# A change to a kernel

A Trainium2 kernel in raw Bass. Each change is traced through the code before it is run; then its result is given, and at the end why.

## The inputs

From the reference program:

~~~python
kernel_name = 'mk_metaformer_d1_conv_nchw256_r4_6d8907'
~~~

The reference program's inputs, by name, type and shape:

~~~text
x: float32 [32, 64, 56, 56]
L0_conv_move1_bias: float32 [64]
L0_conv_w3: float32 [64, 64, 3, 3]
L0_conv_bn1_gamma: float32 [64]
L0_conv_bn1_beta: float32 [64]
L0_conv_bn1_mean: float32 [64]
L0_conv_bn1_var: float32 [64]
L0_conv_prelu1_move: float32 [64]
L0_conv_prelu1_slope: float32 [64]
L0_conv_prelu1_bias: float32 [64]
L0_conv_move2_bias: float32 [64]
L0_conv_w_pw: float32 [64, 64, 1, 1]
L0_conv_bn2_gamma: float32 [64]
L0_conv_bn2_beta: float32 [64]
L0_conv_bn2_mean: float32 [64]
L0_conv_bn2_var: float32 [64]
L0_conv_prelu2_move: float32 [64]
L0_conv_prelu2_slope: float32 [64]
L0_conv_prelu2_bias: float32 [64]
L0_ffn_gate_w: float32 [64, 8]
L0_ffn_gate_b: float32 [8]
L0_ffn_w1: float32 [8, 64, 256]
L0_ffn_b1: float32 [8, 256]
L0_ffn_w2: float32 [8, 256, 64]
L0_ffn_b2: float32 [8, 64]
~~~

## The kernel

This version passes the check below. Parts that the changes do not touch are left out, as marked.

~~~python
import concourse.bass as bass
from concourse import mybir
from contextlib import ExitStack
def metaformer_kernel(nc, x, move1, w3, g1, be1, mu1, va1, pm1, ps1, pb1, move2, w_pw,
                      g2, be2, mu2, va2, pm2, ps2, pb2, gate_w, gate_b, w1, b1, w2, b2, out):
    fp32, bf16 = mybir.dt.float32, mybir.dt.bfloat16
    i32, u32 = mybir.dt.int32, mybir.dt.uint32
    ALU, ACT, AX = mybir.AluOpType, mybir.ActivationFunctionType, mybir.AxisListType
    ds = bass.ds
    IMAGES, C, H, W = x.shape
    E, _, F = w1.shape
    HW = H * W
    PAIRS = IMAGES // 2
    P = 2 * C
    TOKENS = IMAGES * HW
    CAPACITY = -(-5 * TOKENS // (4 * E))
    CHUNK_ROWS = 8
    NCH = H // CHUNK_ROWS
    CW = CHUNK_ROWS * W
    TILES = -(-HW // P)
    LAST = HW - (TILES - 1) * P
    SLOTS = 2 * TILES
    assert 2 * LAST == P
    GROUP = 4
    RGROUP = 3
    NG = -(-TILES // RGROUP)
    ME = 2 * E
    GW = P + 2 * E
    HP, WP = H + 2, W + 2
    TAPS = 9
    XBUF, ZBUF = 4, 3
    GATE, TOKEN, KIND = C, C + 1, C + 2
    UNIT = C + 3
    PLACE = 4
    WIDE = 3 * C
    SUPER = 256
    SUB = SUPER // P
    TP = TOKENS // 2
    GROUPS = E * (E + 1) // 2
    group_at = [e * (2 * E + 1 - e) // 2 for e in range(E + 1)]
    NSUP = (TP + GROUPS * (SUPER - 1)) // SUPER
    BLOCKS0 = (HW + GROUPS * (SUPER - 1)) // SUPER
    BLOCKS1 = -(-HW // SUPER)
    BLOCKS = BLOCKS0 + BLOCKS1 * (PAIRS - 1)
    PACK = 1 << (HW + SUPER).bit_length()
    MID = 128
    assert NSUP - MID <= 256 and PACK * NSUP < 1 << 24
    HC = F // C
    KT = F // P
    WCOLS = F + 2 * KT * C + 2 * KT + 1
    W2_AT, B1_AT, B2_AT = F, F + 2 * KT * C, F + 2 * KT * C + 2 * KT
    RING = 8
    STRIDE = 12
    LOAD_AT, STORE_AFTER, ADD_AT, LAG = 63, 19, 62, 13
    GROUPS_AT = (5, 6, 7, 8, 9, 10, 11)
    SIDE = 2 * STRIDE
    ROUNDS = 7
# ... lines 58 to 60 left out
    PIECES = (13, 12)
    assert sum(PIECES) == TILES and PIECES[0] * GROUPS + GROUPS <= 512
    FILL_ROW, OPEN_ROW = 32, 64
    KROWS = OPEN_ROW + 1
    piece_at = [sum(PIECES[:q]) for q in range(len(PIECES))]
    NPIECE = len(PIECES)
    EPS_C, EPS_T, EPS_BN = 1e-6, 1e-5, 1e-5
    LIMIT = 10000.0
    last_chunk = [min(((min((g + 1) * RGROUP * P, HW)) - 1) // CW, NCH - 1) for g in range(NG)]
    group_tiles = [list(range(g * RGROUP, min((g + 1) * RGROUP, TILES))) for g in range(NG)]
    assert group_tiles[-1] == [TILES - 1]
    scatters = [len(tiles) for tiles in group_tiles]
    group_slot = [min(c + 2, NCH + 1) for c in last_chunk]
    NROWS = BLOCKS * SUPER
    SPARE = RING * SUB * P + 1
    rows = nc.dram_tensor("pairs_by_group", (PLACE * (NROWS + 1), UNIT), fp32).ap()
    row_pairs = rows[PLACE:, :].rearrange("(r u) w -> r (u w)", u=PLACE)[:, 0:2 * UNIT]
    done = nc.dram_tensor("results_by_pair", (PLACE * (SPARE + TP), C), fp32).ap()
    done_pairs = done[PLACE * SPARE:, :].rearrange("(t u) c -> t (u c)", u=PLACE)[:, 0:P]
    wtab = nc.dram_tensor("weights_by_group", (GROUPS, P, WCOLS), fp32).ap()
    x2d = nc.dram_tensor("block_output", (PAIRS, P, HW), fp32).ap()
    x_v = x.rearrange("(n i) c h w -> n (i c) (h w)", i=2)
    out_v = out.rearrange("(n i) c h w -> n (i c) (h w)", i=2)
    PJ = 28
    PP = HW // PJ
# ... lines 86 to 88 left out
    with ctx:
        def sb(name, shape, dt=fp32):
            return ctx.enter_context(nc.sbuf_tensor(name, shape, dt))
        def sem(name):
            return ctx.enter_context(nc.semaphore(name))
        taken = {}
        def part_of(t, p, *shape):
            n = 1
            for d in shape:
                n *= d
            at = taken.get(t.name, 0)
            taken[t.name] = at + n
            names = "abc"[:len(shape)]
            dims = {k: d for k, d in zip(names, shape)}
            return t[0:p, at:at + n].rearrange(f"p ({' '.join(names)}) -> p {' '.join(names)}", **dims)
        X = sb("X", [P, XBUF * HW])
        Z = sb("Z", [P, ZBUF * HW])
        S1 = sb("S1", [P, 2, HP, WP], bf16)
        X2 = sb("X2", [P, TILES * P])
        ROWS = sb("ROWS", [P, 2, TILES, 3 * UNIT])
        SQ = sb("SQ", [P, 2, CW])
        N1S = sb("N1", [P, 2 * CW])
        N2S = sb("N2", [P, 2 * CW])
        N1, N2 = (t[:].rearrange("p (k w) -> p k w", k=2) for t in (N1S, N2S))
        S2 = sb("S2", [P, 2, CW], bf16)
        VAR1 = sb("VAR1", [2 * NCH, CW])
        RA1 = sb("RA1", [2 * NCH, CW])
        RB1 = sb("RB1", [2 * NCH, CW])
        RSTD1 = sb("RSTD1", [2 * NCH, CW])
        SSQ = sb("SSQ", [P, 2, SLOTS])
        SQR = sb("SQR", [P, 2, RGROUP, P])
        LOGS = sb("LOGS", [P, 2, SLOTS, E])
        var2, r0, ra, rb, rst = (sb(n, [P, SLOTS]) for n in ("var2", "r0", "ra", "rb", "rst"))
        mx, imin, ssum, prob, posn = (
            sb(n, [P, SLOTS]) for n in ("mx", "imin", "ssum", "prob", "posn"))
        rowid, newid, part, own, smaller, larger, swapped, group = (
            sb(n, [P, TILES]) for n in ("rowid", "newid", "part", "own", "smaller", "larger", "swapped", "group"))
        rowi, parti, owni = (sb(n, [P, TILES], i32) for n in ("rowi", "parti", "owni"))
        onegroup = sb("onegroup", [P, TILES, GROUPS], bf16)
        rowsel2 = sb("rowsel2", [P, PIECES[0], GROUPS])
        onenew = sb("onenew", [P, TILES, GROUPS], bf16)
        tile_tot2 = sb("tile_tot2", [KROWS, GROUPS], bf16)
        fill, opened, grown, upto, jump, every = (
            sb(n, [P, GROUPS]) for n in ("fill", "opened", "grown", "upto", "jump", "every"))
        addi = sb("addi", [P, GROUPS], i32)
        newb = sb("newb", [P, GROUPS], bf16)
        used = sb("used", [P, 1])
        logit = sb("logit", [P, SLOTS, E])
        shifted = sb("shifted", [P, SLOTS, E])
        expo = sb("expo", [P, SLOTS, E])
        cand = logit
        rowsel = sb("rowsel", [P, SLOTS, E])
        onehot = sb("onehot", [P, SLOTS, E], bf16)
        tile_tot = sb("tile_tot", [SLOTS, E], bf16)
        idx = sb("idx", [P, 2, TILES], u32)
        base = sb("base", [P, E])
# ... lines 145 to 159 left out
        WB = sb("WB", [P, TAPS + 1, P], bf16)
        W3 = part_of(X2, P, C * TAPS)
        ABSW = part_of(X2, P, C * TAPS)
        SW = part_of(X2, P, TAPS + 1, P)
        WPW = sb("WPW", [P, C])
        ABSP = sb("ABSP", [P, C])
        PARAMS = ("va1", "va2", "g1", "g2", "be1", "be2", "mu1", "mu2",
                  "pm1", "pm2", "pb1", "pb2", "ps1", "ps2", "move1", "move2")
        NPAR = len(PARAMS)
        PROWS = NPAR + E * HC + E
        prow = sb("prow", [PROWS, P])
        par = sb("par", [P, PROWS])
        cst = sb("cst", [P, 32])
        biasrow = sb("biasrow", [KROWS, RGROUP, GW], bf16)
        RT = part_of(X, P, RING, SUB, 2 * UNIT)
        RTH = RT.rearrange("p r j (h w) -> p r j h w", h=2)
        XT = part_of(X, P, 2, SUPER)
        HB = part_of(X, P, 2, HC, SUPER)
        WR = part_of(X, P, RING, WCOLS)
        YS = part_of(X, P, 2, SUPER)
        Y2 = part_of(N1S, P, SUB, P)
        SGN = part_of(N1S, P, SUB, P)
        PAIRNO = sb("PAIRNO", [P, RING, SUB], u32)
        SPARES = sb("SPARES", [P, RING, SUB])
        FINITE = part_of(N1S, P, SUB, P).bitcast(i32)
        RES = part_of(X, P, RING, SUB, WIDE)
        PAD = sb("PAD", [P, 2, UNIT])
        BB = sb("BB", [P, GROUPS, 2 * KT + 1])
        RX = ROWS[:].rearrange("p a k r -> p (a k r)")
        kinds = part_of(N2S, 1, NSUP)
        bank = [ctx.enter_context(nc.psum_tensor(f"bank{n}", [P, 512], fp32)) for n in range(8)]
        CEN, VARP, CONV, PW, SPREAD, PRE = bank[0], bank[1], bank[2:4], bank[4], bank[5], bank[7]
        second = [g > 0 and group_slot[g] == group_slot[g - 1] for g in range(NG)]
        ROWP = [PRE if second[g] else bank[6] for g in range(NG)]
        TOT0, SUM0 = SLOTS * E, SLOTS * E + E
        TOT2, SUM2 = SUM0 + E, PIECES[0] * GROUPS
        s_param = sem("param_loaded")
        s_gate = sem("gate_loaded")
        s_w = sem("conv_weights_loaded")
        s_fill = sem("constants_filled")
        s_zero = sem("zeroed")
        s_absw = sem("abs_weights")
        s_sgn = sem("sign_weights")
        s_setp = sem("setup_products")
        s_setstep = sem("setup_step")
        s_setsd = sem("setup_sqrt")
        s_const = sem("channel_constants")
        s_x = [sem("x_even_loaded"), sem("x_odd_loaded")]
        s_cen = sem("centered")
        s_xc = sem("centered_copied")
        s_sq = sem("squared")
        s_vp = sem("variance_partial")
        s_v1 = sem("variance_read")
        s_sd1 = sem("rstd_guess_ready")
        s_nw = sem("newton_step")
        s_r1 = sem("rstd_ready")
        s_bc = sem("rstd_spread")
        s_xn = sem("normalized")
        s_s1 = sem("sign1_ready")
        s_cv = sem("conv_done")
        s_z1 = sem("sum1_ready")
        s_n1 = sem("negative1_ready")
        s_q1 = sem("prelu1_ready")
        s_s2 = sem("sign2_ready")
        s_pw = sem("pointwise_done")
        s_z2 = sem("sum2_ready")
        s_n2 = sem("negative2_ready")
        s_q2 = sem("prelu2_ready")
        s_gw = sem("gate_weights_ready")
        s_br = sem("bias_row_ready")
        s_x2 = sem("block_ready")
        s_tr = sem("rows_transposed")
        s_st = sem("row_stats_ready")
        s_lr = sem("logits_read")
        s_route = sem("route_step")
        s_rv = sem("row_variance")
        s_rs = sem("row_std")
        s_sh = sem("logits_shifted")
        s_ex = sem("exponentials")
        s_oh = sem("onehot_ready")
        s_tt = sem("tile_totals")
        s_of = sem("tile_offsets")
        s_pf = sem("prefix_ready")
        s_og = sem("group_onehot_ready")
        s_ng = sem("new_blocks_ready")
        s_nb = sem("new_blocks_selected")
        s_t2 = sem("group_tile_totals")
        s_t2c = sem("group_totals_copied")
        s_pq = sem("group_prefix_ready")
        s_pv = sem("group_prefix_read")
        s_x2s = [sem(f"block_stored_{j}") for j in range(NCH)]
        s_rr = sem("rows_routed")
        s_sl = sem("rows_scaled")
        s_rw = sem("rows_widened")
        s_sc = [[sem(f"scattered_{'even' if k == 0 else 'odd'}_{g}") for g in range(NG)] for k in range(2)]
        s_pad = sem("blocks_cleared")
        s_rt = [sem(f"super_rows_loaded_{k}") for k in range(RING)]
        s_bb = sem("expert_biases_ready")
        s_wtab = sem("weights_by_group_written")
# ... lines 259 to 278 left out
        FILLS = 26
        GATE_AT = 3 * P
        VAR_STEP = 3
        ROUTE_AT = (0, 0, 5, 7, 8, 11, 12, 14, 14, 14, 15, 17, 17, 18, 24, 24, 27, 31)
        SLICES = 5
        NROUTE = ROUTE_AT[-1]
        GSTEPS = 4
        def wait(eng, s, count):
            if isinstance(count, int) and count <= 0:
                return
            eng.wait_ge(s, count)
        def wait_apart(eng, s, count):
            wait(eng, s, count)
            if not isinstance(count, int):
                eng.sem_inc(s_past, 1)
        def super_tiles(eng, first, end, one):
            passes = (end - first) // RING
            if passes:
                with eng.Fori(0, passes) as n:
                    for u in range(RING):
                        one(n * RING + (first + u), (first + u) % RING)
            for k in range(first + passes * RING, end):
                one(k, k % RING)
        class Pair:
            def __init__(self, n, odd):
                self.n, self.odd = n, odd
            def x(self, c=0, width=HW):
                return ds((self.n % XBUF) * HW + c, width)
            def z(self, c=0, width=CW):
                return ds((self.n % ZBUF) * HW + c, width)
        def software_pipeline(eng, stage, constants=None):
            def run(i, odd):
                pick = lambda k: Pair(i + k, (odd + k) % 2)
                static = isinstance(i, int)
                ok = lambda k: not static or 0 <= i + k < PAIRS
                stage(*(pick(k) if ok(k) else None for k in (2, 1, 0, -1, -2)))
# ... lines 315 to 324 left out
        def hidden(q):
            return (bank[2][:, 0:SUPER], bank[3][:, 0:SUPER], bank[2][:, SUPER:2 * SUPER], bank[4][:, 0:SUPER])[q]
        def image_bank(odd, g):
            return bank[1] if (odd + g) % 2 == 0 else bank[6]
        def units(p):
            return ROWS[:, p.odd].rearrange("p k (u w) -> p k u w", w=UNIT)
        def T3(odd):
            w = PJ * P
            return Z[0:PP, odd * w:odd * w + w]
        def centered(c, alone):
            return SPREAD if alone and c % 2 else CEN
        WTAB_DMAS = E * (2 + 2 * KT) + 1
        INV, BIAS, ABSM, S_, OMS, OM1, NB1P = 0, 2, 4, 6, 8, 9, 11
        B1P, CA, SG2, B2P, NB2P, CB, TS, TA, TBB = 10, 12, 13, 14, 15, 16, 18, 20, 22
        col = lambda k, n=1: cst[:, k:k + n]
        prm = lambda name, n=1: par[:, PARAMS.index(name):PARAMS.index(name) + n]
        @block.gpsimd
        def _(pool):
            n = [0]
            def step(ins):
                n[0] += 1
                ins.then_inc(s_fill, 1)
            def fence():
                pool.wait_ge(s_fill, n[0])
# ... lines 349 to 400 left out
            def vector_clear(c, rou, old):
                if old and c == 0:
                    wait_apart(pool, s_rr, old.n + 1)
                if rou and c == 2:
                    wait_apart(pool, s_sh, rou.n + 1)
                if rou and c in (3, 5, 6):
                    wait_apart(pool, s_route, rou.n * NROUTE + ROUTE_AT[{3: 5, 5: 11, 6: 14}[c]])
                if rou and c == 4:
                    wait_apart(pool, s_sl, rou.n * SLICES + SLICES - 1)
            def add_block(p, j):
                wait_apart(pool, s_q2, p.n * NCH + j + 1)
                wait_apart(pool, s_x2s[j], p.n * 16)
                old = next(g for g in range(NG) if last_chunk[g] >= j and (g + 1) * RGROUP * P >= (j + 1) * CW
                           or g == NG - 1)
                wait(pool, s_tr, (p.n - 1) * NG + old + 1)
                pool.tensor_tensor(X2[:, j * CW:(j + 1) * CW], Z[:, p.z(j * CW)], X[:, p.x(j * CW, CW)],
                                   ALU.add).then_inc(s_x2, 1)
            def scatter_tiles(p, first, end):
                for k in range(first, end):
                    m = P if k < TILES - 1 else LAST
                    pool.indirect_dma_start(
                        rows, bass.IndirectOffsetOnAxis(ap=idx[0:m, p.odd, k:k + 1], axis=0),
                        ROWS[0:m, p.odd, k, :], None).then_inc(s_sc[p.odd][k // RGROUP], 16)
            def one_pass(con, rou, sca):
                for c in range(NCH):
                    late, j = (con, c - 1) if c else (rou, NCH - 1)
                    if sca and c:
                        if c == 1:
                            wait_apart(pool, s_rr, sca.n + 1)
                            wait_apart(pool, s_rw, sca.n + 1)
                            wait_apart(pool, s_pad, sca.n * 16 + 16)
                        scatter_tiles(sca, (c - 1) * TILES // (NCH - 1), c * TILES // (NCH - 1))
                    if late:
                        vector_clear(c, rou, sca)
                        add_block(late, j)
            def run(i, odd):
                pick = lambda k: Pair(i + k, (odd + k) % 2) if not isinstance(i, int) or 0 <= i + k < PAIRS else None
                one_pass(pick(0), pick(-1), pick(-2))
# ... lines 439 to 445 left out
            def scatter_super(k, u):
                wait_apart(pool, s_wide, k + 1)
                for j in range(SUB):
                    pool.indirect_dma_start(
                        done, bass.IndirectOffsetOnAxis(ap=PAIRNO[:, u, j:j + 1], axis=0),
                        RES[:, u, j, :], None,
                    ).then_inc(s_back[u], 16)
            super_tiles(pool, 0, NSUP, scatter_super)
        @block.sync
        def _(sp):
            def load(p):
                sp.dma_start(X[:, p.x()], x_v[ds(p.n, 1)].rearrange("a p m -> (a p) m")).then_inc(s_x[p.odd], 16)
# ... lines 458 to 467 left out
            def load_block(q, odd):
                if isinstance(q, int) and q == 0:
                    for j in range(NCH):
                        sp.wait_ge(s_x2s[j], 16 * PAIRS)
                sp.dma_start(RX[:, odd * HW:odd * HW + HW], x2d[ds(q, 1)].rearrange("a p m -> (a p) m")).then_inc(s_rx[odd], 16)
# ... lines 473 to 476 left out
            def clear_blocks(n):
                at, m = (n * BLOCKS1 + BLOCKS0 - BLOCKS1, BLOCKS1) if n else (0, BLOCKS0)
                wait(sp, s_pad, n * 16)
                sp.dma_start(row_pairs[at * SUPER:(at + m) * SUPER, :].rearrange("(b p) c -> p b c", p=P),
                             PAD[:].rearrange("p j c -> p (j c)").unsqueeze(1).to_broadcast([P, m * SUB, 2 * UNIT])
                             ).then_inc(s_pad, 16)
            def store_block(n, j):
                c = slice(j * CW, (j + 1) * CW)
                wait(sp, s_x2, n * NCH + j + 1)
                sp.dma_start(x2d[n, :, c], X2[:, c]).then_inc(s_x2s[j], 16)
            def group_weights(e):
                g, m = slice(group_at[e], group_at[e + 1]), E - e
                sp.dma_start(wtab[g, 0:C, 0:F], w1[e:e + 1].to_broadcast([m, C, F])).then_inc(s_wtab, 16)
                sp.dma_start(wtab[g, C:P, 0:F], w1[e:E]).then_inc(s_wtab, 16)
                for t in range(KT):
                    rest = w2[e:E, t * P:(t + 1) * P, :]
                    for h, part in ((0, rest[0:1].to_broadcast([m, P, C])), (1, rest)):
                        at = W2_AT + (h * KT + t) * C
                        sp.dma_start(wtab[g, :, at:at + C], part).then_inc(s_wtab, 16)
# ... lines 496 to 510 left out
            for k in range(2):
                for g in range(NG):
                    sp.wait_ge(s_sc[k][g], 16 * scatters[g] * (PAIRS // 2))
            first_rows = row_pairs[0:NSUP * SUPER, :].rearrange("(b r) c -> r c b", r=SUPER)
            sp.dma_start(kinds[:, :], first_rows[0, KIND:KIND + 1, :], allow_slow_non_contiguous=True).then_inc(s_kind, 16)
            def load_rows(k, u):
                sp.dma_start(RT[:, u], row_pairs[ds(k * SUPER, SUPER), :].rearrange("(p j) c -> p j c", j=SUB)).then_inc(s_rt[u], 16)
            def load_weights(k, u):
                group = sp.value_load(kinds[0:1, ds(k, 1)].bitcast(i32), min_val=0, max_val=GROUPS - 1)
                sp.dma_start(WR[:, u], wtab[ds(group, 1)].rearrange("a p w -> (a p) w")).then_inc(s_rt[u], 16)
            def super_tile(k, u):
                wait_apart(sp, s_res, k - RING + 1)
                load_rows(k, u)
                load_weights(k, u)
            def results_back(q, odd):
                last = LOAD_AT - LAG + odd * STRIDE
                for u in range(RING):
                    wait_apart(sp, s_back[u], (q - odd) * (SIDE * 16 * SUB // RING // 2) + ((last - u) // RING + 1) * (16 * SUB))
# ... lines 529 to 536 left out
            def load3(q, odd):
                results_back(q, odd)
                wait(sp, s_c3, NG3 * (q - 1))
                sp.dma_start(T3(odd).rearrange("p (j c) -> p j c", c=P), done_v[ds(q, 1)].rearrange("a p j c -> (a p) j c")).then_inc(s_in3[odd], 16)
            def reload(q, odd):
                wait(sp, s_out[odd], (q - odd) * 8)
                load_block(q, odd)
            def store3(q, odd):
                wait(sp, s_c3, NG3 * (q + 1))
                sp.dma_start(out_v[ds(q, 1)].rearrange("a p m -> (a p) m"),
                             RX[:, odd * HW:odd * HW + HW]).then_inc(s_out[odd], 16)
            def two_pairs(i, first=False):
                for r in range(SIDE):
                    k = LOAD_AT + r
                    super_tile(i * SIDE + k, k % RING)
                    for odd in range(2):
                        if r == odd * STRIDE:
                            load3(i * 2 + odd, odd)
                            if not first:
                                reload(i * 2 + odd, odd)
                        if (r - STORE_AFTER - odd * STRIDE) % SIDE == 0 and not (first and r < STORE_AFTER):
                            store3(i * 2 + odd if r >= STORE_AFTER + odd * STRIDE else i * 2 + odd - 2, odd)
# ... lines 559 to 567 left out
            for u in range(RING):
                sp.wait_ge(s_back[u], 16 * SUB * len(range(u, NSUP, RING)))
            load3(q + 1, 1)
            reload(q + 1, 1)
# ... lines 572 to 576 left out
        def _(pe):
            mm = nc.tensor.matmul
            pe.wait_ge(s_fill, FILLS)
            def parameters():
                pe.wait_ge(s_setstep, 1)
                nc.tensor.transpose(PRE[0:P, 0:PROWS], prow[:, :], ident[0:PROWS, 0:PROWS]).then_inc(s_setp, 1)
            def sign_weights():
                pe.wait_ge(s_gate, 48)
                mm(PW[:, GATE_AT:GATE_AT + E], center[:, :], gw2[:, :], start=True, stop=True)
                pe.wait_ge(s_sgn, 4)
                for t0 in range(0, TAPS + 1, GROUP):
                    bk = (CONV[0], CONV[1], PW)[t0 // GROUP]
                    for t in range(t0, min(t0 + GROUP, TAPS + 1)):
                        last = nc.tensor.transpose(bk[:, (t - t0) * P:(t - t0 + 1) * P], SW[:, t, :], ident[:, :])
                    last.then_inc(s_setp, 1)
            def bias_row():
                pe.wait_ge(s_gw, 1)
                mm(PRE[0:KROWS, 0:GW], col(CB).to_broadcast([P, KROWS]), row_weights[:, :],
                   start=True, stop=True).then_inc(s_setp, 1)
            def center_chunk(cen, c, alone):
                wait(pe, s_sq, cen.n * NCH + c - alone)
                mm(centered(c, alone)[:, 0:CW], center[:, :], X[:, cen.x(c * CW, CW)],
                   start=True, stop=True).then_inc(s_cen, 1)
                if alone and c == 3:
                    parameters()
                if alone and c == 4:
                    sign_weights()
                if alone and c == NCH - 1:
                    bias_row()
# ... lines 606 to 618 left out
            def one_pass(cen, nor, con, rou, old):
                alone = not (nor or con)
                for c in range(NCH):
# ... lines 622 to 647 left out
                    if for_rows:
                        for g in range(NG):
                            if group_slot[g] != rows_slot:
                                continue
                            wait(pe, s_x2, for_rows.n * NCH + last_chunk[g] + 1)
                            before = [b for b in range(g) if second[b] == second[g]]
                            if second[g] and not before:
                                wait(pe, s_pv, for_rows.n * NPIECE)
                            else:
                                wait(pe, s_st, for_rows.n * NG + (before[-1] + 1 if before else 0))
                            if g == 0 and isinstance(for_rows.n, int) and for_rows.n == 0:
                                pe.wait_ge(s_br, 1)
                            m = len(group_tiles[g])
                            mm(ROWP[g][:, 0:m * GW], ones[0:KROWS, :], biasrow[:, 0:m, :].rearrange("p k w -> p (k w)"),
                               start=True, stop=False)
                            for k in group_tiles[g]:
                                at = k % RGROUP * GW
                                last = mm(ROWP[g][:, at:at + GW], X2[:, k * P:(k + 1) * P],
                                          row_weights[:, :], start=False, stop=k == group_tiles[g][-1])
                            last.then_inc(s_tr, 1)
                    if rou and c == 5:
# ... lines 669 to 699 left out
            PT, YT, YB = bank[0], bank[5], bank[7]
# ... lines 701 to 739 left out
            def image_group(q, odd, g):
                if g == 0:
                    wait(pe, s_in3[odd], (q - odd) * 8 + 16)
                wait(pe, s_c3, q * NG3 + g - 1)
                for j in range(GROUP):
                    t = (g * GROUP + j) * P
                    last = nc.tensor.transpose(image_bank(odd, g)[:, j * PP:(j + 1) * PP], T3(odd)[:, t:t + P], ident[0:PP, 0:PP])
                last.then_inc(s_t3, 1)
            super_pass(2, 2)
            super_tiles(pe, 3, ADD_AT, super_pass)
            def two_pairs(i):
                for r in range(SIDE):
                    k = ADD_AT + r
                    super_pass(i * SIDE + k, k % RING)
                    if r % STRIDE in GROUPS_AT:
                        image_group(i * 2 + r // STRIDE, r // STRIDE, GROUPS_AT.index(r % STRIDE))
            two_pairs(0)
            with pe.Fori(0, ROUNDS - 1) as i_n:
# ... lines 758 to 767 left out
        def _(act):
            A = nc.scalar.activation
# ... lines 770 to 780 left out
            def one_pass(cen, nor, con, rou, old):
                for c in range(NCH):
# ... lines 783 to 788 left out
                    if cen:
                        act.wait_ge(s_cen, cen.n * NCH + c + 1)
                        wait_apart(act, s_x2, (cen.n - ZBUF) * NCH + c + 1)
                        src = centered(c, not (nor or con))[:, 0:CW]
                        A(Z[:, cen.z(c * CW)], src, ACT.Copy).then_inc(s_xc, 1)
                        wait(act, s_vp, cen.n * NCH + c - 1)
                        A(SQ[:, (cen.odd + c) % 2, :], src, ACT.Square).then_inc(s_sq, 1)
                        if not (nor or con) and c == 2:
                            act.wait_ge(s_setstep, VAR_STEP)
                            A(col(TS, 2), col(TA, 2), ACT.Abs_reciprocal_sqrt).then_inc(s_setsd, 1)
                    if nor and c == 0:
                        wait_apart(act, s_sd1, nor.n + 1)
                        A(RB1[:, :], RA1[:, :], ACT.Square).then_inc(s_nw, 1)
                    if con:
                        wait_apart(act, s_z1, con.n * NCH + c + 1)
# ... lines 804 to 816 left out
                    if rou and c == 2:
                        act.wait_ge(s_rv, rou.n + 1)
                        A(r0[:, :], var2[:, :], ACT.Abs_reciprocal_sqrt).then_inc(s_rs, 1)
                    if rou and c == 3:
                        act.wait_ge(s_sh, rou.n + 1)
                        A(expo[:], shifted[:], ACT.Exp).then_inc(s_ex, 1)
                    if rou and c == 6:
                        wait(act, s_sl, (rou.n + 1) * SLICES)
                        A(units(rou)[:, :, 2, 0:C], units(rou)[:, :, 0, 0:C], ACT.Copy).then_inc(s_rw, 1)
                    if for_rows:
                        r, odd = for_rows.n, for_rows.odd
                        for g in range(NG):
                            if group_slot[g] != rows_slot:
                                continue
                            wait(act, s_tr, r * NG + g + 1)
                            n = len(group_tiles[g])
                            src = ROWP[g][:, 0:n * GW].rearrange("p (k w) -> p k w", w=GW)
                            if g == 0:
                                wait_apart(act, s_lr, r - 1)
                            A(LOGS[:, odd].rearrange("p (h k) e -> p k h e", h=2)[:, g * RGROUP:g * RGROUP + n],
                              src[:, :, P:GW].rearrange("p k (h e) -> p k h e", h=2), ACT.Copy)
                            wait(act, s_sc[odd][g], (r - odd) * 8 * scatters[g])
                            A(units(for_rows)[:, g * RGROUP:g * RGROUP + n, 0:2, 0:C],
                              src[:, :, 0:P].rearrange("p k (h c) -> p k h c", h=2), ACT.Copy)
                            wait(act, s_st, r * NG + g - 1)
                            for i in range(n):
                                for h in range(2):
                                    k = h * TILES + group_tiles[g][i]
                                    m = P if k % TILES < TILES - 1 else LAST
                                    last = A(SQR[0:m, (odd * NG + g) % 2, i, h * C:h * C + C], src[0:m, i, h * C:h * C + C], ACT.Square,
                                             accum_out=SSQ[0:m, odd, k:k + 1])
                            last.then_inc(s_st, 1)
            software_pipeline(act, one_pass, s_const)
            PT, YT = bank[0], bank[5]
            def super_pass(k, ring, t=True, h=True, y=True, wide=True):
                if t:
                    b = (ring + 1) % 2
                    wait(act, s_pt, k + 2)
                    wait(act, s_h, HC * k)
                    A(XT[:, b, :], PT[:, 0:SUPER], ACT.Copy).then_inc(s_xt, 1)
                if h:
                    wait(act, s_y, k - 1)
                    for q in (1, 0, 2):
                        wait(act, s_h, HC * k + (2 if q == 1 else HC - 1))
                        at = B1_AT + q % 2 * KT + q // 2
                        last = A(HB[:, ring % 2, q, :], hidden(q), ACT.Relu, bias=WR[:, ring, at:at + 1])
                    last.then_inc(s_ha, 1)
                if wide:
                    u = (ring - 3) % RING
                    wait_apart(act, s_res, k - 2)
                    A(RES[:, u, :, P:WIDE], RES[:, u, :, 0:C], ACT.Copy).then_inc(s_wide, 1)
# ... lines 868 to 883 left out
        def _(dve):
            V = nc.vector
            n = [0]
            def step(ins):
                n[0] += 1
                ins.then_inc(s_setstep, 1)
                dve.wait_ge(s_setstep, n[0])
# ... lines 891 to 905 left out
            dve.wait_ge(s_absw, 2)
            step(V.tensor_reduce(col(ABSM), ABSW[:, :], AX.X, ALU.add))
            step(V.tensor_reduce(col(ABSM + 1), ABSP[:, :], AX.X, ALU.add))
            step(V.tensor_scalar(col(ABSM), col(ABSM), 1.0 / (C * TAPS), None, ALU.mult))
            step(V.tensor_scalar(col(ABSM + 1), col(ABSM + 1), 1.0 / C, None, ALU.mult))
# ... lines 911 to 935 left out
            for t0 in range(0, TAPS + 1, GROUP):
                t1 = min(t0 + GROUP, TAPS + 1)
                bk = (CONV[0], CONV[1], PW)[t0 // GROUP]
                step(V.tensor_copy(WB[:, t0:t1, :], bk[:, 0:(t1 - t0) * P].rearrange("p (t m) -> p t m", m=P)))
            V.memset(SSQ[:], 1.0).then_inc(s_const, 1)
            def part16(t):
                return t[0:KROWS].rearrange("p a b -> p (a b)")[:, 0:GW]
            high, middle = part16(onehot), part16(onenew)
            rest, low = part16(rowsel), part16(cand)
            dve.wait_ge(s_setp, 5)
            step(V.memset(biasrow[:], 0.0))
            step(V.tensor_copy(high, PRE[0:KROWS, 0:GW]))
            step(V.tensor_tensor(rest, PRE[0:KROWS, 0:GW], high, ALU.subtract))
            step(V.tensor_copy(middle, rest))
            step(V.tensor_tensor(low, rest, middle, ALU.subtract))
            for r, piece in ((0, high), (FILL_ROW, middle), (OPEN_ROW, low)):
                step(V.tensor_copy(biasrow[r:r + 1], piece[r:r + 1].unsqueeze(1).to_broadcast([1, RGROUP, GW])))
            dve.sem_inc(s_br, 1)
            over = lambda ap, m: ap.unsqueeze(1).to_broadcast([P, SLOTS, m])
            spread = lambda ap: ap.unsqueeze(2).to_broadcast([P, SLOTS, E])
            images = lambda ap: ap.rearrange("p (h k) -> p k h", h=2)
            def route(p, c):
                r = [ROUTE_AT[c]]
                def op(ins, s=None):
                    if s is not None:
                        ins.then_inc(s, 1)
                        return
                    r[0] += 1
                    ins.then_inc(s_route, 1)
                    wait(dve, s_route, p.n * NROUTE + r[0])
                if c == 0:
                    dve.wait_ge(s_st, (p.n + 1) * NG)
                    op(V.tensor_scalar(var2[:], SSQ[:, p.odd], 1.0 / C, EPS_T, ALU.mult, ALU.add), s_rv)
                if c == 1:
                    dve.wait_ge(s_rs, p.n + 1)
                    op(V.tensor_tensor(ra[:], r0[:], r0[:], ALU.mult))
                    op(V.scalar_tensor_tensor(out=rb[:], in0=ra[:], scalar=-0.5, in1=var2[:], op0=ALU.mult, op1=ALU.mult))
                    op(V.scalar_tensor_tensor(out=rst[:], in0=rb[:], scalar=1.5, in1=r0[:], op0=ALU.add, op1=ALU.mult))
                    V.tensor_tensor(logit[:], LOGS[:, p.odd], spread(rst[:]), ALU.mult).then_inc(s_lr, 1)
                    dve.wait_ge(s_lr, p.n + 1)
                    op(V.tensor_tensor(logit[:], logit[:], over(gb[:, :], E), ALU.add))
                    op(V.tensor_reduce(mx[:], logit[:], AX.X, ALU.max))
                    op(V.tensor_tensor(shifted[:], logit[:], spread(mx[:]), ALU.subtract), s_sh)
                if c == 2:
                    dve.wait_ge(s_sh, p.n + 1)
                    op(V.scalar_tensor_tensor(out=cand[:], in0=shifted[:], scalar=0.0, in1=over(iota8[:, :], E),
                                              op0=ALU.is_ge, op1=ALU.mult))
                    op(V.tensor_reduce(imin[:], cand[:], AX.X, ALU.min))
                if c == 3:
                    op(V.tensor_tensor(onehot[:], over(iota8[:, :], E), spread(imin[:]), ALU.is_equal))
                    V.memset(onehot[LAST:P, TILES - 1, :], 0.0)
                    op(V.memset(onehot[LAST:P, SLOTS - 1, :], 0.0), s_oh)
                if c == 4:
                    V.tensor_tensor(smaller[:], imin[:, 0:TILES], imin[:, TILES:SLOTS], ALU.min)
                    V.tensor_tensor(swapped[:], imin[:, 0:TILES], imin[:, TILES:SLOTS], ALU.is_gt)
                    op(V.tensor_tensor(larger[:], imin[:, 0:TILES], imin[:, TILES:SLOTS], ALU.max))
                    op(V.scalar_tensor_tensor(out=group[:], in0=smaller[:], scalar=1.0, in1=smaller[:], op0=ALU.add, op1=ALU.mult))
                    op(V.scalar_tensor_tensor(out=group[:], in0=group[:], scalar=-0.5, in1=larger[:], op0=ALU.mult, op1=ALU.add))
# ... lines 994 to 997 left out
                if c == 6:
                    dve.wait_ge(s_ex, p.n + 1)
                    op(V.tensor_reduce(ssum[:], expo[:], AX.X, ALU.add))
                    op(V.reciprocal(prob[:], ssum[:]))
                if c == 7:
# ... lines 1003 to 1017 left out
                if c == 10:
                    op(V.tensor_tensor(rowsel[:], rowsel[:], onehot[:], ALU.mult))
                    op(V.tensor_reduce(posn[:], rowsel[:], AX.X, ALU.add))
                def piece(q):
                    n, k = PIECES[q], slice(piece_at[q], piece_at[q] + PIECES[q])
                    dve.wait_ge(s_pq, p.n * NPIECE + q + 1)
                    op(V.tensor_tensor(rowsel2[:, 0:n, :], PRE[:, 0:n * GROUPS].rearrange("p (k g) -> p k g", g=GROUPS),
                                       onegroup[:, k, :], ALU.mult), s_pv)
                def piece_rows(q):
                    n, k = PIECES[q], slice(piece_at[q], piece_at[q] + PIECES[q])
                    dve.wait_ge(s_pv, p.n * NPIECE + q + 1)
                    op(V.tensor_reduce(rowid[:, k], rowsel2[:, 0:n, :], AX.X, ALU.add))
                if c == 11:
                    dve.wait_ge(s_pq, p.n * NPIECE + 1)
# ... lines 1032 to 1058 left out
                    V.scalar_tensor_tensor(out=units(p)[:, :, 2, GATE], in0=posn[:, 0:TILES], scalar=float(CAPACITY),
                                           in1=prob[:, 0:TILES], op0=ALU.is_lt, op1=ALU.mult)
                if c == 15:
                    op(V.tensor_scalar(rowi[:], rowid[:], float(PACK * MID), None, ALU.add))
                    V.tensor_scalar(owni[:], rowi[:], PACK.bit_length() - 1, None, ALU.arith_shift_right)
                    op(V.tensor_scalar(parti[:], rowi[:], PACK - 1, None, ALU.bitwise_and))
                    dve.wait_ge(s_nb, p.n + 1)
                    op(V.tensor_reduce(newid[:], onenew[:], AX.X, ALU.add))
                if c == 16:
                    op(V.scalar_tensor_tensor(out=newid[:], in0=newid[:], scalar=float(MID - 1), in1=owni[:],
                                              op0=ALU.add, op1=ALU.subtract))
                    op(V.scalar_tensor_tensor(out=newid[:], in0=parti[:], scalar=float(SUPER + 1), in1=newid[:],
                                              op0=ALU.is_ge, op1=ALU.mult))
                    op(V.tensor_tensor(own[:], owni[:], newid[:], ALU.add))
                    op(V.scalar_tensor_tensor(out=part[:], in0=own[:], scalar=float(SUPER), in1=parti[:],
                                              op0=ALU.mult, op1=ALU.add))
                    V.scalar_tensor_tensor(out=idx[:, p.odd, :], in0=part[:], scalar=float(PLACE), in1=swapped[:],
                                           op0=ALU.mult, op1=ALU.subtract).then_inc(s_rr, 1)
                assert r[0] == ROUTE_AT[c + 1]
            def scale_rows(p, i):
                k = slice(i * TILES // SLICES, (i + 1) * TILES // SLICES)
                n = k.stop - k.start
                both = units(p)[:, k, 0:2, 0:C]
                V.tensor_tensor(both, both, images(rst[:])[:, k].unsqueeze(3).to_broadcast([P, n, 2, C]),
                                ALU.mult).then_inc(s_sl, 1)
            def one_pass(cen, nor, con, rou, old):
                for c in range(NCH):
                    late, j = (con, c - 1) if c else (rou, NCH - 1)
                    norm, jn = (nor, c - 1) if c else (con, NCH - 1)
                    first = nor and c == 0
                    if first:
                        wait(dve, s_vp, (nor.n + 1) * NCH)
                        V.tensor_scalar(VAR1[:, :], VARP[0:2 * NCH, 0:CW], EPS_C, None, ALU.add).then_inc(s_v1, 1)
                    if con:
                        dve.wait_ge(s_cv, con.n * NCH + c + 1)
                        z = Z[:, con.z(c * CW)]
                        V.scalar_tensor_tensor(out=z, in0=CONV[(con.odd + c) % 2][:, 0:CW], scalar=col(S_), in1=z,
                                               op0=ALU.mult, op1=ALU.add).then_inc(s_z1, 1)
                    if norm:
                        dve.wait_ge(s_bc, norm.n * NCH + jn + 1)
                        dve.wait_ge(s_xc, norm.n * NCH + jn + 1)
                        z = Z[:, norm.z(jn * CW)]
                        V.tensor_tensor(z, z, SPREAD[:, 0:CW], ALU.mult).then_inc(s_xn, 1)
                    if old and c == 0:
                        route(old, 14)
                    if rou and c >= 2:
                        route(rou, {2: 0, 3: 2, 4: 5, 5: 8, 6: 11}[c])
                    if rou and c == 5:
                        scale_rows(rou, 4)
                    if first:
                        wait(dve, s_nw, nor.n * 2 + 1)
                        V.tensor_tensor(RB1[:, :], RB1[:, :], VAR1[:, :], ALU.mult).then_inc(s_nw, 1)
                    if late:
                        dve.wait_ge(s_pw, late.n * NCH + j + 1)
                        z = Z[:, late.z(j * CW)]
                        V.scalar_tensor_tensor(out=z, in0=PW[:, 0:CW], scalar=col(S_ + 1), in1=z,
                                               op0=ALU.mult, op1=ALU.add).then_inc(s_z2, 1)
                    if con:
                        dve.wait_ge(s_n1, con.n * NCH + c + 1)
                        z = Z[:, con.z(c * CW)]
                        V.scalar_tensor_tensor(out=z, in0=N1[:, c % 2, :], scalar=col(OM1), in1=z,
                                               op0=ALU.mult, op1=ALU.add).then_inc(s_q1, 1)
                    if first:
                        wait(dve, s_nw, nor.n * 2 + 2)
                        wait(dve, s_bc, nor.n * NCH)
                        V.scalar_tensor_tensor(out=RSTD1[:, :], in0=RB1[:, :], scalar=-3.0, in1=RA1[:, :],
                                               op0=ALU.add, op1=ALU.mult).then_inc(s_r1, 1)
                    if old and c == 0:
                        route(old, 15)
# ... lines 1128 to 1147 left out
            YB = bank[7]
# ... lines 1149 to 1159 left out
                    def gstep(ins, wait=wait):
                        g[0] += 1
                        ins.then_inc(s_g, 1)
                        wait(dve, s_g, (k - 2) * GSTEPS + g[0])
# ... lines 1164 to 1176 left out
            def add_group(q, odd, g):
                if g == 0:
                    wait_apart(dve, s_rx[odd], (q - odd) * 8 + 16)
                wait(dve, s_t3, q * NG3 + g + 1)
                part = RX[:, odd * HW:odd * HW + HW].rearrange("p (t j) -> p j t", j=PJ)[:, g * GROUP:(g + 1) * GROUP, :]
                V.scalar_tensor_tensor(out=part, in0=image_bank(odd, g)[:, 0:GROUP * PP].rearrange("p (j t) -> p j t", t=PP),
                                       scalar=col(CB), in1=part, op0=ALU.add, op1=ALU.add).then_inc(s_c3, 1)
# ... lines 1184 to 1187 left out
            with dve.Fori(0, ROUNDS) as i_n:
                for r in range(SIDE):
                    k = ADD_AT + r
                    super_pass(i_n * SIDE + k, k % RING)
                    if r % STRIDE in GROUPS_AT:
                        add_group(i_n * 2 + r // STRIDE, r // STRIDE, GROUPS_AT.index(r % STRIDE))
            for k in range(ADD_AT + ROUNDS * SIDE, NSUP + 2):
                super_pass(k, k % RING, h=k < NSUP)
# ... lines 1196 to 1198 left out
_INS = ['x', 'L0_conv_move1_bias', 'L0_conv_w3', 'L0_conv_bn1_gamma', 'L0_conv_bn1_beta', 'L0_conv_bn1_mean',
# ... lines 1200 to 1203 left out
def kernel(**inputs):
# ... lines 1205 to 1210 left out
    for name in _INS:
        a = _np.ascontiguousarray(inputs[name])
        arrays[f"in_{name}_dram"] = a
        args.append(nc.dram_tensor(f"in_{name}_dram", a.shape, _mybir.dt.from_np(a.dtype), kind="ExternalInput").ap())
    shape = inputs['x'].shape
    args.append(nc.dram_tensor("out_0_dram", shape, _mybir.dt.float32, kind="ExternalOutput").ap())
# ... lines 1217 to 1220 left out
~~~

## The check

Each version is built for the chip and then run in the instruction-level simulator with its race detector on. The run must end, and the outputs must be finite and agree with the reference within bounds. A version can fail by a data race, a semaphore race, a deadlock, NaN or inf, wrong values, a read of memory that it has not written, or a refusal by the build. The simulator fills memory that was never written with NaN and refuses most reads of bytes that still belong to an earlier tile. The race detector takes semaphore waits and drains, with what follows from them, as order. Queue order serves between TensorE's matmuls and transposes, except in the row-tile case below; on another engine it does not order a compute instruction's write after an earlier compute instruction's read, whatever the distance. It also counts as data races, when nothing orders them, two engines on one PSUM bank and 32-partition quadrant, reads included; two matmuls from different row tiles of one tiling mode into one bank and quadrant; and two Pool instructions in which different Q7 cores both read or both write the same 16 partitions, the cores being counted from each operand's start partition. A wait on an engine's compute instruction covers its earlier compute instructions. Most reads of SBUF or PSUM bytes last written under another tensor's name are refused, padding included.

## Change 1, to the kernel above

~~~diff
--- before.py
+++ after.py
@@ -116,7 +116,8 @@
         RB1 = sb("RB1", [2 * NCH, CW])
         RSTD1 = sb("RSTD1", [2 * NCH, CW])
         SSQ = sb("SSQ", [P, 2, SLOTS])
-        SQR = sb("SQR", [P, 2, RGROUP, P])
+        SQR = sb("SQR", [P, 2, RGROUP, P], bf16)
+        SQW = sb("SQW", [P, 2, RGROUP, P])
         LOGS = sb("LOGS", [P, 2, SLOTS, E])
         var2, r0, ra, rb, rst = (sb(n, [P, SLOTS]) for n in ("var2", "r0", "ra", "rb", "rst"))
         mx, imin, ssum, prob, posn = (
@@ -189,6 +190,7 @@
         kinds = part_of(N2S, 1, NSUP)
         bank = [ctx.enter_context(nc.psum_tensor(f"bank{n}", [P, 512], fp32)) for n in range(8)]
         CEN, VARP, CONV, PW, SPREAD, PRE = bank[0], bank[1], bank[2:4], bank[4], bank[5], bank[7]
+        WIDE_FROM = group_slot.index(NCH)
         second = [g > 0 and group_slot[g] == group_slot[g - 1] for g in range(NG)]
         ROWP = [PRE if second[g] else bank[6] for g in range(NG)]
         TOT0, SUM0 = SLOTS * E, SLOTS * E + E
@@ -230,6 +232,7 @@
         s_x2 = sem("block_ready")
         s_tr = sem("rows_transposed")
         s_st = sem("row_stats_ready")
+        s_ss = sem("row_squares_summed")
         s_lr = sem("logits_read")
         s_route = sem("route_step")
         s_rv = sem("row_variance")
@@ -839,6 +842,10 @@
                             A(units(for_rows)[:, g * RGROUP:g * RGROUP + n, 0:2, 0:C],
                               src[:, :, 0:P].rearrange("p k (h c) -> p k h c", h=2), ACT.Copy)
                             wait(act, s_st, r * NG + g - 1)
+                            if g >= WIDE_FROM:
+                                wait(act, s_ss, (r - 1) * (NG - WIDE_FROM) + g - WIDE_FROM)
+                                A(SQW[:, (g - WIDE_FROM) % 2, 0:n, :], src[:, :, 0:P], ACT.Square).then_inc(s_st, 1)
+                                continue
                             for i in range(n):
                                 for h in range(2):
                                     k = h * TILES + group_tiles[g][i]
@@ -965,6 +972,7 @@
                     wait(dve, s_route, p.n * NROUTE + r[0])
                 if c == 0:
                     dve.wait_ge(s_st, (p.n + 1) * NG)
+                    dve.wait_ge(s_ss, (p.n + 1) * (NG - WIDE_FROM))
                     op(V.tensor_scalar(var2[:], SSQ[:, p.odd], 1.0 / C, EPS_T, ALU.mult, ALU.add), s_rv)
                 if c == 1:
                     dve.wait_ge(s_rs, p.n + 1)
@@ -1081,11 +1089,21 @@
                 both = units(p)[:, k, 0:2, 0:C]
                 V.tensor_tensor(both, both, images(rst[:])[:, k].unsqueeze(3).to_broadcast([P, n, 2, C]),
                                 ALU.mult).then_inc(s_sl, 1)
+            def row_squares(p, g):
+                n, k = len(group_tiles[g]), group_tiles[g][0]
+                dve.wait_ge(s_st, p.n * NG + g + 1)
+                V.tensor_reduce(SSQ[:, p.odd].rearrange("p (h k) -> p k h", h=2)[:, k:k + n],
+                                SQW[:, (g - WIDE_FROM) % 2, 0:n].rearrange("p k (h c) -> p k h c", h=2),
+                                AX.X, ALU.add).then_inc(s_ss, 1)
             def one_pass(cen, nor, con, rou, old):
                 for c in range(NCH):
                     late, j = (con, c - 1) if c else (rou, NCH - 1)
                     norm, jn = (nor, c - 1) if c else (con, NCH - 1)
                     first = nor and c == 0
+                    if rou and c in (1, 2):
+                        for g in range(WIDE_FROM, NG):
+                            if group_slot[g] == c - 1 + NCH:
+                                row_squares(rou, g)
                     if first:
                         wait(dve, s_vp, (nor.n + 1) * NCH)
                         V.tensor_scalar(VAR1[:, :], VARP[0:2 * NCH, 0:CW], EPS_C, None, ALU.add).then_inc(s_v1, 1)
~~~

### Trace

1. Hunks in order.
 - `SQR` becomes bf16; a new fp32 `SQW` [P,2,3,P] is added.
 - `WIDE_FROM = group_slot.index(NCH)` is added.
 - Semaphore `s_ss` is added.
 - ACT: for `g >= WIDE_FROM`, one wide Square of PSUM into `SQW[:, (g-WIDE_FROM)%2]`, incrementing `s_st`; it replaces the accumulating Squares.
 - DVE route step 0 gains a wait on `s_ss`.
 - DVE: `row_squares` reduces `SQW` into `SSQ` and increments `s_ss`; it is called at c = 1 and 2 for `rou`.

2. Numbers. `PIECES` gives TILES = 25. With P = 128 and `2 * LAST == P`, HW = 24·128+64 = 3136, so C = 64, H = W = 56, NCH = 7, CW = 448, NG = 9. `last_chunk` is 0,1,2,3,4,5,5,6,6 and `group_slot` is 2,3,4,5,6,7,7,8,8. So `WIDE_FROM` = 5 and four groups are wide: 5 and 6 in slot 7, 7 and 8 in slot 8. `second` holds for 6 and 8. `SQW` half 0 serves groups 5 and 7, half 1 serves 6 and 8.

3. Shapes and legality. The ACT source `src[:, :, 0:P]` is [128,n,128] of PSUM and the output is fp32 SBUF of the same shape. The reduction takes [128,n,2,64] to [128,n,2] in `SSQ`, and `(h k) -> k h` matches the old index `h * TILES + k`. VectorE may reduce along the free dimension. `SQR` holds discarded squares only; the Trainium skill's activation tables page says the accumulator adds the fp32 results, so bf16 there does not round the sums. Space grows by 3072-1536 = 1536 bytes per partition; the total cannot be formed from the printed lines.

4. Do rows 64-127 of tile 24 matter? Formerly they kept the memset of 1.0; now they hold sums of squares of `ROWP[8]`, which the ACT copy into `units` already reads on all 128 rows. A sum of squares plus EPS_T is positive, and `onehot[LAST:P, ...]` is zeroed later. Whether X2's last 64 columns are cleared lies in unseen lines, but the same matmul and copy consume them. No new unwritten byte appears.

5. Counts of `s_st`. Wide groups increment once and `continue` skips the old increment; narrow ones still increment once. Nine per pair, so `(p.n + 1) * NG` and PE's `s_st` waits hold. `s_ss` rises by four per pair, in order 5, 6 at c = 1 and 7, 8 at c = 2, and route 0 runs at c = 2 after them. Only DVE increments it, so the waits cannot be met by mixed sources.

6. Can it hang? DVE at c = 1 needs ACT's groups 5 and 6, which go with `rows_slot` 7; that mapping is in left-out lines, but slot 7 corresponds to c = 0 of the next pass. ACT group 5 needs `s_ss` ≥ (r-1)·4, from an earlier pass. Group 7 needs chunk 6 of X2, which hangs on DVE's c = 0 work. DVE's c = 2 reads then follow ACT's c = 1. No cycle appears.

7. `SSQ` on DVE: the write of half `p.odd` follows the read by route 0 two pairs earlier. That read raised `s_rv`, ACT waited on it before `s_rs`, and DVE waited on `s_rs` in route 1. Closed. The reader in route 0 waits on `s_ss` ≥ (n+1)·4. Closed too. ACT's narrow groups touch other `SSQ` columns.

8. Is the reuse of `SQW` closed by the new wait? Number the wide groups m = 4r + (g-5). Half m%2 was last read by item m-2, whose completion makes `s_ss` = m-1. ACT waits only for `(r - 1) * (NG - WIDE_FROM) + g - WIDE_FROM` = m-4. For r = 3, g = 7: m = 14, needed 13, awaited 10. At 10, the read of g = 5 for this pair (item 12) need not have begun. The counted wait is short by three, so another order must supply it.

9. Group 5 of pair r+1 after group 7 of pair r: DVE reads group 7 at c = 2 before route 0, which increments `s_rv`. ACT at c = 2 executes `act.wait_ge(s_rv, rou.n + 1)`, covering earlier DVE instructions. That crossing is ordered, and likewise group 6 after 8.

10. Group 7 after group 5 within one pair, steady pass. ACT at c = 1 runs, before the row groups, `wait_apart(act, s_z1, con.n * NCH + c + 1)`. DVE raises that count at c = 1 after `row_squares(rou, 5)` and `(rou, 6)`, which stand at the top of the loop body. So when `con` exists the reads are covered, and the short count does no harm.

11. The last trip with `rou`. `software_pipeline` passes `pick(k) if ok(k) else None` for (2,1,0,-1,-2). In the draining pass i = PAIRS, `con` is None while `rou` is pair PAIRS-1. The `if con` wait on `s_z1` is skipped. ACT's remaining printed waits before `SQW[:, 0]` is written by group 7 are:
 - `s_tr` ≥ 9r+8;
 - `s_sc[odd][7]` for pair r-2's scatters;
 - `s_st` ≥ 9r+6, ACT's own group 5;
 - `s_ss` ≥ 4r-2, i.e. through group 6 of pair r-1.

12. Does `s_tr` carry the order? PE group 7 waits on `s_x2` for chunk 6 and on `s_st` ≥ 9r+6 (`before[-1]` = 5). Chunk 6 comes from Pool's `add_block(late, 6)` at c = 0, waiting on `s_q2`, raised by DVE for `late` of c = 0, ahead of the c = 1 reads. Pool also waits on `s_rr` of `old`; the call of route 16 is in left-out DVE lines. Calls 14 and 15 are printed at c = 0. Nothing printed puts the `s_q2` or `s_rr` increment after the c = 1 `row_squares`. Lines left out of ACT's and PE's passes could hold a further wait, but none is shown.

13. So in the draining pass, ACT's Square for group 7 writes `SQW[:, 0]` while DVE's reduction of group 5 may still be reading it; group 8 against 6 on half 1 is the same. ScalarE and VectorE are unsynchronized engines by the Trainium skill's overview, so only semaphores could order them.

14. Weighing: the counts, shapes and `SSQ` hand-offs close. The steady reuse closes through `s_z1`, and the tail reuse does not. The detector works on order rather than on timing, so this should be reported even if the values come out right. The remaining doubt is the left-out lines and the unformed space total. The forecast is a data race on `SQW` in the last pair's pass.

Verdict before the run: it fails with a data race (chance of passing: 20 in 100).

### Result

The version failed with a data race.

~~~text
RaceCondition: Single-core race (core 0)
WRITE(SQW) without proper synchronization with prior op READ(SQW) which is DVE instruction #1678, but this WRITE is only synchronized with DVE instructions through #1677.
Prior Instruction I-12201 : DVE TensorReduce wait:S[row_stats_ready]>=141 out=[dt.float32@SSQ_set+65:[[100, 128], [1, 3], [25, 2]]] in=[dt.float32@SQW_set:[[768, 128], [64, 6], [1, 64]]] op=AluOpType.add axis=AxisListType.X  update:S[row_squares_summed]++1
Current Instruction I-9880 : ACT Activation wait:S[row_squares_summed]>=58 out=[dt.float32@SQW_set:[[768, 128], [1, 384]]] in=[dt.float32@bank6_set:[[512, 128], [144, 3], [1, 128]], 0, 1, 0] func=ActivationFunctionType.Square  update:S[row_stats_ready]++1
~~~

## Trying a fix

Step 13 found this fault, from the counts in steps 8 and 11. The WRITE waits for `row_squares_summed` >= 58, so r = 15, g = 7; the READ's `row_stats_ready` >= 141 means group 5 of pair 15. Its reduction makes the count 61, which the repair must await.

~~~diff
--- before.py
+++ after.py
@@ -844,5 +844,5 @@
                             wait(act, s_st, r * NG + g - 1)
                             if g >= WIDE_FROM:
-                                wait(act, s_ss, (r - 1) * (NG - WIDE_FROM) + g - WIDE_FROM)
+                                wait(act, s_ss, r * (NG - WIDE_FROM) + g - WIDE_FROM - 1)
                                 A(SQW[:, (g - WIDE_FROM) % 2, 0:n, :], src[:, :, 0:P], ACT.Square).then_inc(s_st, 1)
                                 continue
~~~

Item m of the wide groups now awaits m-1 reductions, so the last reader of its half of `SQW` is done in every pass. Groups 7 and 8 wait for DVE's reductions at c = 1, which need groups 5 and 6 only, likely finished at c = 0; no cycle shows. Negative counts for pair 0 are skipped by `wait`. A deadlock through left-out lines, or a second fault hidden so far, remains a small risk. Chance of passing: 88 in 100.

The patched version passed the check.

The pass confirms that the raised count closes the hand-off and brings no deadlock in the simulator; the patched version was not run on a chip. It cures the fault: each count is just what the half's last reader reaches, and the whole change stays. The forecast's "need groups 5 and 6 only" is too narrow: those reductions also stand behind DVE's c = 0 work, such as `route(old, 15)`. Its "likely finished at c = 0" rested on left-out lines.

## Why change 1 failed

The rule is that a write after a read on another engine needs semaphore order; it comes from the check and the message. In the earlier pairs ACT's `if con:` wait on `s_z1` protected the overwrites by groups 7 and 8, not the `s_ss` wait that was written for them. The Trainium skill's overview calls unsynced concurrent access to the same memory a real hazard, so a chip is exposed to corrupted row sums; whether the timing overlaps there is not run.

The trace in hindsight. The forecast before the run was right, by the real cause. Steps 8, 10 and 11 decided it, and they hold. Steps 6 and 12 leaned on left-out lines for the slot mapping and for a possible further wait. The result shows that no such wait covers this pair, and that the space total was no obstacle to the build. The companion pair in step 13, group 8 over group 6, is not reported; the patched version closes it too, waiting for 62 at pair 15, the count that group 6's reduction reaches.

To carry over. When a change adds a hand-off through a reused buffer between two engines inside a software pipeline, compute the release count each overwrite needs. Then retest any order borrowed from another stage's wait in the filling and draining passes, wherever that stage is None.
